# A change to a kernel

A Trainium2 kernel in raw Bass. Each change is traced through the code before it is run; then its result is given, and at the end why.

## The inputs

From the reference program:

~~~python
kernel_name = 'mk_adaln_attn_ffn_d1_seqx_r8_2bda4a'
~~~

The reference program's inputs, by name, type and shape:

~~~text
x: float32 [64, 32, 512]
cond_128: float32 [64, 128]
fside_S_0: float32 [32]
L0_cond_W0: float32 [128, 128]
L0_cond_b0: float32 [128]
L0_cond_W1: float32 [128, 128]
L0_cond_b1: float32 [128]
L0_cond_W2: float32 [128, 8]
L0_cond_b2: float32 [8]
L0_cond_weight: float32 [8, 32, 32, 1]
L0_cond_bias_k: float32 [8, 32]
L0_attn_Wq: float32 [512, 4096]
L0_attn_bq: float32 [4096]
L0_attn_Wk: float32 [512, 4096]
L0_attn_bk: float32 [4096]
L0_attn_Wv: float32 [512, 4096]
L0_attn_bv: float32 [4096]
L0_attn_Wo: float32 [4096, 512]
L0_attn_bo: float32 [512]
L0_attn_gq: float32 [4096]
L0_attn_gk: float32 [4096]
L0_cond2_weight: float32 [32, 8, 9]
L0_cond2_c_weight: float32 [32, 128]
L0_ffn_qweight_t: int8 [512, 512]
L0_ffn_wscale: float32 [512]
L0_ffn_bias: float32 [512]
~~~

## The kernel

This version passes the check below. Parts that the changes do not touch are left out, as marked.

~~~python
from contextlib import ExitStack
import numpy as np
import concourse.bass as bass
from concourse import mybir
BATCH, SEQ, DM = 64, 32, 512
ROWS = BATCH * SEQ
P = 128
QUADS = P // SEQ
GROUPS = ROWS // P
HALVES = 2
HG = GROUPS // HALVES
HROWS = HG * P
CHUNK = 512
CHUNKS = HROWS // CHUNK
HEADS, HD = 32, 128
INNER = HEADS * HD
KT = DM // P
PAIRS = HEADS // 2
PIECE = 2 * KT * HD
NEXP = 8
# ... lines 21 to 24 left out
XW = DM + 2 * PAD
EPS = 1e-6
SCALE = float(HD) ** -0.5
# ... lines 28 to 31 left out
for _name, _n in (("cT", BATCH), ("cTq", BATCH), ("w0", HD), ("w1", HD), ("b0", 1), ("b1", 1), ("w2", NEXP),
                  ("b2", NEXP), ("mix", 2 * SEQ * NEXP), ("ccw", SEQ), ("fside", 1), ("convw", TSETS * SEQ),
                  ("bq", HEADS), ("bk", HEADS), ("bv", HEADS), ("gq", HEADS), ("gk", HEADS)):
    PACK[_name] = slice(_at, _at + _n)
    _at += _n
PACK_COLS = _at
UNITS = PAIRS * HG
PROJ = 4 * HEADS
PIECES = HEADS + 2 * PAIRS
def program(nc, x, pack, rowc, wqk, wv, wo, qw, out):
# ... lines 42 to 46 left out
    x1d = nc.dram_tensor("x1_scratch", (ROWS, DM), f32).ap()
    ctx = ExitStack()
    with ctx:
        def sb(name, shape, dt, stack=ctx):
            return stack.enter_context(nc.sbuf_tensor(name, shape, dt))
        def sem(name):
            return ctx.enter_context(nc.semaphore(name))
        cst = sb("cst", [P, PACK_COLS], f32)
        rows = sb("rows", [P, 3, DM], f32)
        ones = sb("ones", [P, P], f32)
        hc = sb("hc", [P, 5, HEADS], f32)
        hcur = [sb(f"hcur{i}", [P, 5], f32) for i in range(2)]
# ... lines 59 to 64 stand in the diff
            return cst[:, PACK[name]]
        attn = ExitStack()
        hTh = sb("hTh", [P, KT, HROWS], f32r, attn)
        hTl = sb("hTl", [P, KT, HROWS], f32r, attn)
        sc = sb("sc", [P, HEADS * HG * SEQ], f32, attn)
        xin = sc[:, 0:HG * DM]
        prod = sc[:, HG * DM:HG * DM + 4 * 2 * SEQ * NEXP]
        raw = [sb(f"raw{i}", [P, PIECE], f32, attn) for i in range(2)]
        w1h = [sb(f"w1h{i}", [P, PIECE], f32r, attn) for i in range(2)]
        w1l = [sb(f"w1l{i}", [P, PIECE], f32r, attn) for i in range(2)]
# ... lines 75 to 78 left out
        acc = sb("acc", [P, 2, HROWS], f32, attn)
        mean = sb("mean", [P, HG * SEQ + HG], f32, attn)
        rr = sb("rr", [P, HG, SEQ], f32, attn)
        bd = sb("bd", [P, HG, P], f32, attn)
        bdb = sb("bdb", [P, HG, P], f32, attn)
        phase = ExitStack()
        qk = [[sb(f"{n}T{i}", [P, HROWS], f32, phase) for i in range(2)] for n in "qk"]
        sq = [sb(f"sq{i}", [P, CHUNK], f32, phase) for i in range(4)]
        phase.close()
# ... lines 88 to 100 stand in the diff
        smr = sb("smr", [P, 2 * HG], f32, phase)
        phase.close()
        attn.close()
        ffn = ExitStack()
        SL = 4
        xim = [sb(f"xim{i}", [P, QUADS, XW], f32, ffn) for i in range(SL)]
        xg = [sb(f"xg{i}", [P, DM], f32, ffn) for i in range(SL)]
        qwi = sb("qwi", [P, KT, DM], i8, ffn)
        qwb = sb("qwb", [P, KT, DM], bf16, ffn)
# ... lines 110 to 114 left out
        qT = [sb(f"qTr{i}", [P, KT, P], bf16, ffn) for i in range(2)]
        st = [sb(f"st{i}", [P, 4], f32, ffn) for i in range(SL)]
        zz = [sb(f"zz{i}", [P, DM], f32, ffn) for i in range(2)]
        zo = [sb(f"zo{i}", [P, DM], f32, ffn) for i in range(SL)]
        ffn.close()
        ps = ctx.enter_context(nc.psum_tensor("ps", [P, 8, 512], f32))
        s_cst = sem("s_cst")
        s_rows = sem("s_rows")
        s_x = sem("s_x")
        s_raw = [sem("s_raw0"), sem("s_raw1")]
        s_cut = sem("s_cut")
        s_split = sem("s_split")
# ... lines 127 to 132 stand in the diff
        s_att = sem("s_att")
        s_atx = sem("s_atx")
        s_mp = sem("s_mp")
        s_mix = sem("s_mix")
        s_bd = sem("s_bd")
        s_ht = sem("s_ht")
# ... lines 139 to 141 left out
        s_proj = sem("s_proj")
        s_pev = sem("s_pev")
        s_acc = sem("s_acc")
        s_sc = sem("s_sc")
        s_sev = sem("s_sev")
        s_tot = sem("s_tot")
        s_mean = sem("s_mean")
# ... lines 149 to 151 left out
        s_pt = sem("s_pt")
        s_v = sem("s_v")
        s_vev = sem("s_vev")
        s_pv = sem("s_pv")
        s_oh = sem("s_oh")
        s_ol = sem("s_ol")
        s_y = sem("s_y")
        s_ya = sem("s_ya")
        s_x1 = sem("s_x1")
        s_qw = sem("s_qw")
# ... lines 162 to 167 stand in the diff
        s_tr = sem("s_tr")
        s_qT = sem("s_qT")
        s_d = sem("s_d")
        s_xb = sem("s_xb")
# ... lines 172 to 199 stand in the diff
        @block.sync
        def _(sp):
            sp.dma_start(cst[:], pack).then_inc(s_cst, 16)
            xr = x.rearrange("(h g p) n -> h p g n", h=HALVES, p=P)
            x1r = x1d.rearrange("(h g p) n -> h p g n", h=HALVES, p=P)
            xo = xin.rearrange("p (g n) -> p g n", g=HG)
            for h in range(HALVES):
                if h:
                    sp.wait_ge(s_pt, h * PAIRS)
                sp.dma_start(xo, xr[h]).then_inc(s_x, 16)
                for s in range(2):
                    if h:
                        sp.wait_ge(s_split, h * PIECES + s - 1)
                    sp.dma_start(raw[s][:], wqk[s]).then_inc(s_raw[s], 16)
                if h:
                    sp.wait_ge(s_ya, h * UNITS)
                    sp.dma_start(x1r[h - 1], yacc[:]).then_inc(s_x1, 16)
                with sp.Fori(1, HEADS // 2) as i:
                    for s in range(2):
                        sp.wait_ge(s_split, 2 * i + (h * PIECES + s - 1))
                        sp.dma_start(raw[s][:], wqk[bass.ds(2 * i + s, 1)].rearrange("a p n -> p (a n)")
                                     ).then_inc(s_raw[s], 16)
                with sp.Fori(0, PAIRS) as i:
                    for s, w in ((0, wv), (1, wo)):
# ... lines 224 to 253 stand in the diff
        def _(pool):
            pool.dma_start(rows[:], rowc).then_inc(s_rows, 16)
            nc.gpsimd.memset(ones[:], 1.0).then_inc(s_init, 1)
# ... lines 257 to 272 stand in the diff
                              w1h[s], w1l[s])
                def pair(i, s, used):
                    n = h * (PIECES // 2) + HEADS // 2 + 2 * i + s + 1
# ... lines 276 to 286 stand in the diff
                nc.gpsimd.memset(xim[s][:, :, 0:PAD], 0.0)
                last = nc.gpsimd.memset(xim[s][:, :, DM:XW], 0.0)
            last.then_inc(s_fin, 1)
            pool.wait_ge(s_init, 4)
            nc.gpsimd.affine_select(out=ident[:], in_=ident[:], compare_op=ALU.not_equal, fill=1.0, base=0,
# ... lines 292 to 298 stand in the diff
            mm = nc.tensor.matmul
            pe.wait_ge(s_cst, 16)
            mm(ps[:, 4, 0:BATCH], c_("w0"), c_("cT"), start=True, stop=True).then_inc(s_mlp, 1)
            for q in range(QUADS):
                last = mm(ps[32 * q:32 * q + 32, 7, 0:GROUPS], c_("ccw"),
                          c_("cTq")[:, q * GROUPS:(q + 1) * GROUPS], start=True, stop=True,
                          tile_position=(0, 32 * q))
            last.then_inc(s_mlp, 1)
# ... lines 307 to 318 stand in the diff
                    if not first:
                        pe.wait_ge(s_pev, h * PROJ + 4 * i + m - 3)
                    c = m % 2
                    for kt in range(KT):
                        w = slice((m // 2) * KT * HD + kt * HD, (m // 2) * KT * HD + (kt + 1) * HD)
                        for j, (a, b) in enumerate(((w1h, hTh), (w1l, hTh), (w1h, hTl))):
                            last = mm(ps[:, m, :], a[s][:, w], b[:, kt, c * CHUNK:(c + 1) * CHUNK],
                                      start=kt == 0 and j == 0, stop=kt == KT - 1 and j == 2)
                    last.then_inc(s_proj, 1)
            def scores(h, i, s, first):
                pe.wait_ge(s_pev, h * PROJ + 4 * i + 4)
                if not first:
                    pe.wait_ge(s_sev, h * HEADS + i - 1)
                for g in range(HG):
                    for q in range(QUADS):
                        r = slice(g * P + 32 * q, g * P + 32 * q + 32)
# ... lines 335 to 347 stand in the diff
                       start=True, stop=False)
                    for g in range(4):
                        last = mm(ps[:, t % 4, g * P:(g + 1) * P],
                                  xin[:, (4 * c + g) * DM + kt * P:(4 * c + g) * DM + (kt + 1) * P],
# ... lines 352 to 358 stand in the diff
                proj(h, 2, 0, False)
                scores(h, 1, 1, True)
                with pe.Fori(1, HEADS // 2 - 1) as i:
                    proj(h, 2 * i + 1, 1, False)
                    scores(h, 2 * i, 0, False)
                    proj(h, 2 * i + 2, 0, False)
                    scores(h, 2 * i + 1, 1, False)
                proj(h, HEADS - 1, 1, False)
                scores(h, HEADS - 2, 0, False)
# ... lines 368 to 412 stand in the diff
                                          b[s][:, hh * DM:(hh + 1) * DM], start=hh == 0 and j == 0,
                                          stop=hh == 1 and j == 2)
                        last.then_inc(s_y, 1)
                run_units(pe, step)
# ... lines 417 to 423 stand in the diff
                        for q in range(QUADS):
                            last = mm(ps[32 * q:32 * q + 32, k % SL, :],
                                      c_("convw")[:, t * SEQ:(t + 1) * SEQ],
                                      xim[k % SL][:, q, t * TPAR:t * TPAR + DM], start=t == 0,
                                      stop=t == TSETS - 1, tile_position=(0, 32 * q))
                    last.then_inc(s_cv, 1)
                v = k - 2
                if there(i, v):
# ... lines 432 to 435 left out
                        pe.wait_ge(s_fin, 2)
                    for kt in range(KT):
                        last = nc.tensor.transpose(ps[:, 4 + v % 2, 0:256].bitcast(bf16)[:, kt * P:(kt + 1) * P],
                                                   qb[v % 2][:, kt * P:(kt + 1) * P], ident[:])
                    last.then_inc(s_tr, 1)
# ... lines 441 to 449 stand in the diff
                                  stop=kt == KT - 1)
                    last.then_inc(s_d, 1)
            run_groups(pe, group)
        @block.scalar
        def _(act):
            fn = nc.scalar.activation
            act.wait_ge(s_mlp, 1)
            fn(gel1[:], ps[:, 4, 0:BATCH], ACT.Gelu, bias=c_("b0")).then_inc(s_gel, 1)
            act.wait_ge(s_mlp, 3)
# ... lines 459 to 473 stand in the diff
                       ).then_inc(s_hth, 1)
                def evac(i, s, j, first):
                    n = 2 * i + s
                    fn(hcur[s][:], hc[:, :, bass.ds(n, 1)].rearrange("p a o -> p (a o)"), ACT.Copy).then_inc(s_hc, 1)
                    act.wait_ge(s_hc, h * HEADS + n + 1)
                    bq, bk, _, g, gb = (hcur[s][:, j:j + 1] for j in range(5))
                    for m in range(4):
                        c = slice((m % 2) * CHUNK, (m % 2 + 1) * CHUNK)
                        act.wait_ge(s_proj, h * PROJ + 4 * n + m + 1)
                        if not first:
                            act.wait_ge(s_acc, h * PROJ + 4 * n + m - 3)
                        fn(sq[m][:], ps[:, m, :], ACT.Square, bias=bq if m < 2 else bk)
                        if j and m == 0:
                            act.wait_ge(s_sc, h * HEADS + n - 1)
                        if m < 2:
                            fn(qk[0][s][:, c], ps[:, m, :], ACT.Identity, bias=gb, scale=g).then_inc(s_pev, 1)
                        else:
                            fn(qk[1][s][:, c], ps[:, m, :], ACT.Identity, bias=bk).then_inc(s_pev, 1)
# ... lines 492 to 494 left out
                with act.Fori(1, HEADS // 2) as i:
                    evac(i, 0, 1, False)
                    evac(i, 1, 1, False)
                act.wait_ge(s_mean, 3 * h + 2)
                fn(mean[:], mean[:], ACT.Sqrt).then_inc(s_sqrt, 1)
                def exps(i, n):
# ... lines 501 to 531 stand in the diff
                    act.wait_ge(s_cv, n + 1)
                    if k >= 2:
                        act.wait_ge(s_q, 6 * n - 6)
                    fn(yc[k % 2][:], ps[:, k % SL, :], ACT.Identity, bias=convb[:, bass.ds(n, 1)]
                       ).then_inc(s_yc, 1)
                v = k - 2
                if there(i, v):
                    act.wait_ge(s_tr, SL * i + v + 1)
                    if v >= 2:
# ... lines 541 to 547 stand in the diff
            red = nc.vector.tensor_reduce
            dve.wait_ge(s_cst, 16)
            nc.vector.tensor_copy(hc[:, 0:3, :].rearrange("p a n -> p (a n)"),
                                  cst[:, PACK["bq"].start:PACK["bv"].stop])
            tt(hc[:, 3, :], c_("gq"), c_("gk"), ALU.mult).then_inc(s_gs, 1)
            dve.wait_ge(s_gs, 1)
            tt(hc[:, 4, :], hc[:, 3, :], c_("bq"), ALU.mult).then_inc(s_gs, 1)
# ... lines 555 to 562 stand in the diff
            tt(att[:], ps[:, 6, 0:GROUPS * NEXP].rearrange("p (g e) -> p g e", e=NEXP),
               c_("b2").rearrange("p (o e) -> p o e", o=1).to_broadcast([P, GROUPS, NEXP]), ALU.add
               ).then_inc(s_att, 1)
            dve.wait_ge(s_att, 1)
            red(amt[:, 0:GROUPS], att[:], AX, ALU.max).then_inc(s_att, 1)
            dve.wait_ge(s_att, 2)
            tt(att[:], att[:], a3, ALU.subtract).then_inc(s_att, 1)
            dve.wait_ge(s_atx, 1)
            red(amt[:, GROUPS:], att[:], AX, ALU.add).then_inc(s_att, 1)
            dve.wait_ge(s_att, 4)
            nc.vector.reciprocal(amt[:, GROUPS:], amt[:, GROUPS:]).then_inc(s_att, 1)
# ... lines 574 to 580 stand in the diff
                tt(pr, c_("mix").rearrange("p (o m e) -> p o m e", o=1, e=NEXP).to_broadcast([P, 4, 2 * SEQ, NEXP]),
                   att[:, 4 * c:4 * c + 4, :].rearrange("p g (o e) -> p g o e", o=1
                                                        ).to_broadcast([P, 4, 2 * SEQ, NEXP]),
# ... lines 584 to 599 stand in the diff
                        dve.wait_ge(s_pev, h * PROJ + 4 * n + m + 1)
                        if first:
                            nc.vector.tensor_copy(a, sq[m][:]).then_inc(s_acc, 1)
                        else:
                            dve.wait_ge(s_acc, h * PROJ + 4 * n + m - 3)
                            tt(a, a, sq[m][:], ALU.add).then_inc(s_acc, 1)
                def score_out(n, s):
                    dve.wait_ge(s_sc, h * HEADS + n + 1)
                    ts(sc[:, bass.ds(n * HG * SEQ, HG * SEQ)], ps[:, S0 + s, 0:HG * SEQ], 1.0, None, ALU.mult
                       ).then_inc(s_sev, 1)
                squares(0, True)
                with dve.Fori(0, HEADS // 2 - 1) as i:
# ... lines 612 to 615 left out
                squares(HEADS - 1, False)
                score_out(HEADS - 2, 0)
                score_out(HEADS - 1, 1)
                dve.wait_ge(s_tot, h + 1)
                mk = mean[:, 0:HG * SEQ].rearrange("p (g j) -> p g j", j=SEQ)
                for c in range(CHUNKS):
# ... lines 622 to 630 stand in the diff
                stt(rr[:], mk, SCALE,
                    mean[:, HG * SEQ:].rearrange("p (g o) -> p g o", o=1).to_broadcast([P, HG, SEQ]),
                    ALU.mult, ALU.mult).then_inc(s_mean, 1)
                dve.wait_ge(s_mean, 3 * h + 3)
                def softmax(i, n, part):
# ... lines 636 to 642 stand in the diff
                           rr[:].rearrange("p (o g) j -> p o (g j)", o=1).to_broadcast([P, 2, HG * SEQ]), ALU.mult
                           ).then_inc(s_sm, 1)
                    elif part == 1:
                        dve.wait_ge(s_sm, b + 1)
                        red(smx[:], sma[:], AX, ALU.max).then_inc(s_sm, 1)
                    elif part == 2:
                        dve.wait_ge(s_sm, b + 2)
                        tt(sma[:], sma[:], smx[:].rearrange("p (g o) -> p g o", o=1).to_broadcast(wide),
                           ALU.subtract).then_inc(s_sm, 1)
                    elif part == 4:
                        dve.wait_ge(s_exp, h * PAIRS + 2 * i + n + 1)
                        red(smr[:], smb[:], AX, ALU.add).then_inc(s_sm, 1)
                    elif part == 5:
                        dve.wait_ge(s_sm, b + 4)
                        nc.vector.reciprocal(smr[:], smr[:]).then_inc(s_sm, 1)
                        dve.wait_ge(s_sm, b + 5)
                        tt(sma[:], smb[:], smr[:].rearrange("p (g o) -> p g o", o=1).to_broadcast(wide),
# ... lines 660 to 683 stand in the diff
                        softmax(i, k // HG + 1, k % HG)
                run_units(dve, step)
            def group(i, k):
                if there(i, k):
                    n = SL * i + k
# ... lines 689 to 693 left out
                    ts(guarded, am, 1.0 / QMAX, 1e-12, ALU.mult, ALU.max).then_inc(s_q, 1)
                    ts(isc, am, 1.0 / QMAX, None, ALU.mult)
# ... lines 696 to 698 left out
                    ts(b[:], a[:], inv, QMAX, ALU.mult, ALU.min).then_inc(s_q, 1)
                    dve.wait_ge(s_q, 6 * n + 4)
                    ts(qr[k % 2][:], b[:], -QMAX, ROUND, ALU.max, ALU.add).then_inc(s_q, 1)
# ... lines 702 to 704 left out
                    ts(qb[k % 2][:], qr[k % 2][:], -ROUND, None, ALU.add).then_inc(s_q, 1)
                w = k - 3
                if there(i, w):
                    n = SL * i + w
                    dve.wait_ge(s_d, n + 1)
                    stt(zz[w % 2][:], ps[:, 6 + w % 2, :], st[w % SL][:, 3:4], rows[:, 1, :], ALU.mult, ALU.mult
# ... lines 711 to 717 stand in the diff
def kernel(x, cond_128, fside_S_0, L0_cond_W0, L0_cond_b0, L0_cond_W1, L0_cond_b1, L0_cond_W2, L0_cond_b2,
           L0_cond_weight, L0_cond_bias_k, L0_attn_Wq, L0_attn_bq, L0_attn_Wk, L0_attn_bk, L0_attn_Wv, L0_attn_bv,
           L0_attn_Wo, L0_attn_bo, L0_attn_gq, L0_attn_gk, L0_cond2_weight, L0_cond2_c_weight, L0_ffn_qweight_t,
           L0_ffn_wscale, L0_ffn_bias):
    import concourse.bacc as bacc
# ... lines 723 to 727 left out
    a[:, PACK["cTq"]] = c.reshape(GROUPS, QUADS, CD).transpose(2, 1, 0).reshape(CD, BATCH)
# ... lines 729 to 732 left out
    a[:, PACK["w2"]] = L0_cond_W2
    a[:, PACK["b2"]] = np.asarray(L0_cond_b2)[None, :]
    mix = np.zeros((SEQ, 2 * SEQ, NEXP), f)
    mix[:, 0:SEQ] = np.asarray(L0_cond_weight)[..., 0].transpose(2, 1, 0)
    mix[0, SEQ:] = np.asarray(L0_cond_bias_k).T
    a[:, PACK["mix"]] = np.tile(mix.reshape(SEQ, -1), (QUADS, 1))
    a[:, PACK["ccw"]] = np.asarray(L0_cond2_c_weight).T
    a[:, PACK["fside"]] = np.tile(np.asarray(fside_S_0), QUADS)[:, None]
    w = np.asarray(L0_cond2_weight)
    per = w.shape[1]
    conv = np.zeros((TPAR, SEQ, TSETS, SEQ), f)
    for t in range(TAPS):
        for o in range(SEQ):
# ... lines 746 to 748 left out
    for n, v in (("bq", L0_attn_bq), ("bk", L0_attn_bk), ("bv", L0_attn_bv), ("gq", L0_attn_gq), ("gk", L0_attn_gk)):
        a[:, PACK[n]] = np.asarray(v).reshape(HEADS, HD).T
    rowc = np.ascontiguousarray(np.broadcast_to(
        np.stack([np.asarray(v) for v in (L0_attn_bo, L0_ffn_wscale, L0_ffn_bias)])[None], (P, 3, DM)))
    wqk = np.stack([np.asarray(v).reshape(KT, P, HEADS, HD).transpose(2, 1, 0, 3) for v in (L0_attn_Wq, L0_attn_Wk)],
                   axis=2).reshape(HEADS, P, PIECE)
    wv = np.asarray(L0_attn_Wv).reshape(KT, P, PAIRS, 2 * HD).transpose(2, 1, 0, 3).reshape(PAIRS, P, PIECE)
    wo = np.asarray(L0_attn_Wo).reshape(PAIRS, 2, HD, DM).transpose(0, 2, 1, 3).reshape(PAIRS, P, PIECE)
    qw = np.ascontiguousarray(np.asarray(L0_ffn_qweight_t).reshape(KT, P, DM).transpose(1, 0, 2)).view(np.int32)
    arrays = {"x": np.asarray(x).reshape(ROWS, DM), "pack": a, "rowc": rowc, "wqk": wqk, "wv": wv, "wo": wo,
              "qw": qw.reshape(P, KT * DM // 4)}
# ... lines 760 to 766 left out
    return r.results[0]["out"].reshape(BATCH, SEQ, DM)
~~~

## The check

Each version is built for the chip and then run in the instruction-level simulator with its race detector on. The run must end, and the outputs must be finite and agree with the reference within bounds. A version can fail by a data race, a semaphore race, a deadlock, NaN or inf, wrong values, a read of memory that it has not written, or a refusal by the build. The simulator fills memory that was never written with NaN and refuses most reads of bytes that still belong to an earlier tile. The race detector takes semaphore waits and drains, with what follows from them, as order. Queue order serves between TensorE's matmuls and transposes, except in the row-tile case below; on another engine it does not order a compute instruction's write after an earlier compute instruction's read, whatever the distance. It also counts as data races, when nothing orders them, two engines on one PSUM bank and 32-partition quadrant, reads included; two matmuls from different row tiles of one tiling mode into one bank and quadrant; and two Pool instructions in which different Q7 cores both read or both write the same 16 partitions, the cores being counted from each operand's start partition. A wait on an engine's compute instruction covers its earlier compute instructions. Most reads of SBUF or PSUM bytes last written under another tensor's name are refused, padding included.

## Change 1, to the kernel above

~~~diff
--- before.py
+++ after.py
@@ -59,6 +59,7 @@
         convb = sb("convb", [P, GROUPS], f32)
         att = sb("att", [P, GROUPS, NEXP], f32)
         amt = sb("amt", [P, 2 * GROUPS], f32)
+        bvp = [sb(f"bvp{i}", [P, 2], f32) for i in range(2)]
         mixT = sb("mixT", [P, GROUPS, 2 * SEQ], f32)
         yacc = sb("yacc", [P, HG, DM], f32)
         def c_(name):
@@ -88,13 +89,13 @@
         phase = ExitStack()
         gel1 = sb("gel1", [P, BATCH], f32, phase)
         gel2 = sb("gel2", [P, BATCH], f32, phase)
-        gel2r = sb("gel2r", [P, BATCH, SEQ], f32, phase)
+        gw = sb("gw", [P, BATCH, NEXP], f32, phase)
         phase.close()
         phase = ExitStack()
-        vt = [sb(f"vt{i}", [P, 2 * HD], f32, phase) for i in range(2)]
+        vt = [sb(f"vt{i}", [P, 2 * HD], f32, phase) for i in range(4)]
         oh = [sb(f"oh{i}", [P, 2, P], f32r, phase) for i in range(2)]
         ol = [sb(f"ol{i}", [P, 2, P], f32r, phase) for i in range(2)]
-        pt = [sb(f"pt{i}", [P, 2, HG, SEQ], f32, phase) for i in range(2)]
+        pt = [sb(f"pt{i}", [P, 2, HG, P], f32, phase) for i in range(2)]
         sma = sb("sma", [P, 2 * HG, SEQ], f32, phase)
         smb = sb("smb", [P, 2 * HG, SEQ], f32, phase)
         smx = sb("smx", [P, 2 * HG], f32, phase)
@@ -127,6 +128,7 @@
         s_init = sem("s_init")
         s_gs = sem("s_gs")
         s_hc = sem("s_hc")
+        s_bv = sem("s_bv")
         s_mlp = sem("s_mlp")
         s_gel = sem("s_gel")
         s_rep = sem("s_rep")
@@ -162,6 +164,8 @@
         s_fin = sem("s_fin")
         s_qwb = sem("s_qwb")
         s_xim = [sem(f"s_xim{i}") for i in range(SL)]
+        s_xg = [sem(f"s_xg{i}") for i in range(SL)]
+        s_ptz = sem("s_ptz")
         s_cv = sem("s_cv")
         s_yc = sem("s_yc")
         s_q = sem("s_q")
@@ -172,28 +176,29 @@
         s_z = sem("s_z")
         s_zo = sem("s_zo")
         s_out = [sem(f"s_out{i}") for i in range(SL)]
-        V0, Y0, S0, O0 = 0, 2, 4, 4
+        VB, Y0, S0, O0 = (0, 1, 6, 7), 2, 4, 4
         def rnd(t):
             return t.bitcast(f32)
-        LOOPS = PAIRS // 2 - 1
+        FILL, TURN = 6, 2 * HG
+        TURNS = PAIRS // 2 - 1
         def run_units(eng, step):
-            for k in range(3):
+            for k in range(FILL):
                 step(0, k)
-            with eng.Fori(0, LOOPS) as i:
-                for k in range(3, 2 * HG + 3):
+            with eng.Fori(0, TURNS) as i:
+                for k in range(FILL, FILL + TURN):
                     step(i, k)
-            for k in range(3, 2 * HG + 2):
-                step(LOOPS, k)
+            for k in range(FILL, TURN + 4):
+                step(TURNS, k)
         def live(i, k):
-            return k >= 0 and not (isinstance(i, int) and 16 * i + k >= UNITS)
+            return k >= 0 and not (isinstance(i, int) and TURN * i + k >= UNITS)
         def run_groups(eng, step):
-            for k in range(SL):
+            for k in range(2 * SL - 1):
                 step(0, k)
-            with eng.Fori(0, GROUPS // SL - 1) as i:
-                for k in range(SL, 2 * SL):
+            with eng.Fori(0, GROUPS // SL - 2) as i:
+                for k in range(2 * SL - 1, 3 * SL - 1):
                     step(i, k)
-            for k in range(SL, 2 * SL - 1):
-                step(GROUPS // SL - 1, k)
+            for k in range(2 * SL - 1, 3 * SL - 1):
+                step(GROUPS // SL - 2, k)
         def there(i, k):
             return k >= 0 and not (isinstance(i, int) and SL * i + k >= GROUPS)
         block = ctx.enter_context(nc.Block())
@@ -224,30 +229,22 @@
                         sp.wait_ge(s_split, 2 * i + (h * PIECES + HEADS + s - 1))
                         sp.dma_start(raw[s][:], w[bass.ds(i, 1)].rearrange("a p n -> p (a n)")
                                      ).then_inc(s_raw[s], 16)
-            sp.wait_ge(s_ya, HALVES * UNITS)
-            sp.dma_start(x1r[HALVES - 1], yacc[:]).then_inc(s_x1, 16)
-            rowg = x1d.rearrange("(g p) n -> g p n", p=P)
             chan = x1d.rearrange("(g q i) n -> g i q n", q=QUADS, i=SEQ)
-            outg = out.rearrange("(g p) n -> g p n", p=P)
             def load(g, s):
                 for t in range(TPAR):
                     sp.dma_start(xim[s][32 * t:32 * t + 32, :, PAD - t:PAD - t + DM],
                                  chan[bass.ds(g, 1)].rearrange("a i q n -> i (a q) n")).then_inc(s_xim[s], 16)
-                sp.dma_start(xg[s][:], rowg[bass.ds(g, 1)].rearrange("a p n -> p (a n)")).then_inc(s_xim[s], 16)
             sp.wait_ge(s_fin, 1)
-            sp.wait_ge(s_x1, 16 * HALVES)
+            sp.wait_ge(s_x1, 16)
             for s in range(SL):
                 load(s, s)
+            sp.wait_ge(s_ya, HALVES * UNITS)
+            sp.dma_start(x1r[HALVES - 1], yacc[:]).then_inc(s_x1, 16)
+            sp.wait_ge(s_x1, 16 * HALVES)
             with sp.Fori(0, GROUPS // SL - 1) as i:
                 for s in range(SL):
-                    sp.wait_ge(s_zo, SL * i + s + 1)
-                    sp.dma_start(outg[bass.ds(SL * i + s, 1)].rearrange("a p n -> p (a n)"), zo[s][:]
-                                 ).then_inc(s_out[s], 16)
+                    sp.wait_ge(s_cv, SL * i + s + 1)
                     load(SL * i + s + SL, s)
-            for s in range(SL):
-                sp.wait_ge(s_zo, GROUPS - SL + s + 1)
-                sp.dma_start(outg[GROUPS - SL + s], zo[s][:]).then_inc(s_out[s], 16)
-            sp.wait_ge(s_x1, 16 * HALVES)
             for s in range(SL):
                 sp.wait_ge(s_out[s], 16 * (GROUPS // SL))
         @block.gpsimd
@@ -257,16 +254,17 @@
             nc.gpsimd.memset(bd[:], 0.0).then_inc(s_init, 1)
             nc.gpsimd.memset(bdb[:], 0.0).then_inc(s_init, 1)
             def split(h, k, s, n, used, hi, lo):
-                pool.wait_ge(*used)
+                if used:
+                    pool.wait_ge(*used)
                 pool.wait_ge(s_raw[s], 16 * n)
                 nc.gpsimd.tensor_tensor(hi[:], raw[s][:], ones[:, 0:1].to_broadcast([P, PIECE]), ALU.mult
                                         ).then_inc(s_cut, 1)
                 pool.wait_ge(s_cut, h * PIECES + k + 1)
                 nc.gpsimd.tensor_tensor(lo[:], raw[s][:], rnd(hi[:]), ALU.subtract).then_inc(s_split, 1)
             pool.wait_ge(s_init, 3)
-            with pool.Fori(0, HALVES) as h:
+            for h in range(HALVES):
                 for s in range(2):
-                    split(h, s, s, h * (PIECES // 2) + 1, (s_proj, h * PROJ), w1h[s], w1l[s])
+                    split(h, s, s, h * (PIECES // 2) + 1, h and (s_proj, h * PROJ), w1h[s], w1l[s])
                 with pool.Fori(1, HEADS // 2) as i:
                     for s in range(2):
                         split(h, 2 * i + s, s, h * (PIECES // 2) + i + 1, (s_proj, h * PROJ + 8 * i + 4 * (s - 1)),
@@ -276,11 +274,15 @@
                     split(h, HEADS + 4 * i + 2 * s, 0, n, used, wvh[s], wvl[s])
                     split(h, HEADS + 4 * i + 2 * s + 1, 1, n, used, woh[s], wol[s])
                 for s in range(2):
-                    pair(0, s, (s_y, h * UNITS))
+                    pair(0, s, h and (s_y, h * UNITS))
+                pool.wait_ge(s_sc, h * HEADS + HEADS)
+                pool.wait_ge(s_acc, h * PROJ + PROJ)
+                for s in range(2):
+                    nc.gpsimd.memset(pt[s][:], 0.0).then_inc(s_ptz, 1)
                 with pool.Fori(1, PAIRS // 2) as i:
                     for s in range(2):
                         pair(i, s, (s_y, h * UNITS + 2 * HG * i + HG * (s - 1)))
-            pool.wait_ge(s_ya, HALVES * UNITS)
+            pool.wait_ge(s_v, HALVES * UNITS)
             pool.wait_ge(s_pt, HALVES * PAIRS)
             nc.gpsimd.memset(ident[:], 0.0).then_inc(s_init, 1)
             for s in range(SL):
@@ -292,7 +294,7 @@
                                     pattern=[[-1, P]], channel_multiplier=1).then_inc(s_fin, 1)
             with pool.Fori(0, GROUPS // SL) as i:
                 for s in range(SL):
-                    pool.wait_ge(s_xim[s], 80 * i + 80)
+                    pool.wait_ge(s_xg[s], 16 * i + 16)
                     nc.gpsimd.tensor_tensor(xg[s][:], xg[s][:], rows[:, 2, :], ALU.add).then_inc(s_xb, 1)
         @block.tensor
         def _(pe):
@@ -307,12 +309,12 @@
             pe.wait_ge(s_gel, 1)
             mm(ps[:, 5, 0:BATCH], c_("w1"), gel1[:], start=True, stop=True).then_inc(s_mlp, 1)
             pe.wait_ge(s_rep, 1)
-            for g in range(GROUPS):
-                last = mm(ps[:, 6, g * NEXP:(g + 1) * NEXP],
-                          gel2r[:, QUADS * g:QUADS * g + QUADS, :].rearrange("p b j -> p (b j)"), c_("w2"),
-                          start=True, stop=True)
+            pe.wait_ge(s_init, 3)
+            for q in range(QUADS):
+                last = mm(ps[32 * q:32 * q + 32, 6, 0:GROUPS * NEXP], ones[:, 0:32],
+                          gw[:].rearrange("p (g q) e -> p q g e", q=QUADS)[:, q], start=True, stop=True,
+                          tile_position=(0, 32 * q))
             last.then_inc(s_mlp, 1)
-            pe.wait_ge(s_init, 3)
             def proj(h, i, s, first):
                 pe.wait_ge(s_split, h * PIECES + i + 1)
                 for m in range(4):
@@ -335,13 +337,15 @@
                         last = mm(ps[32 * q:32 * q + 32, S0 + s, g * SEQ:(g + 1) * SEQ], qk[0][s][:, r],
                                   qk[1][s][:, r], start=True, stop=True, tile_position=(0, 32 * q))
                 last.then_inc(s_sc, 1)
-            with pe.Fori(0, HALVES) as h:
+            for h in range(HALVES):
                 pe.wait_ge(s_x, 16 * h + 16)
-                pe.wait_ge(s_bd, h + 1)
-                pe.wait_ge(s_ya, h * UNITS)
-                pe.wait_ge(s_vev, h * UNITS)
+                if h:
+                    pe.wait_ge(s_ya, h * UNITS)
+                    pe.wait_ge(s_vev, h * UNITS)
                 for t in range(2 * KT):
                     c, kt = t // KT, t % KT
+                    if kt == 0:
+                        pe.wait_ge(s_bd, CHUNKS * h + c + 1)
                     if t >= 4:
                         pe.wait_ge(s_htl, h * 2 * KT + t - 3)
                     mm(ps[:, t % 4, :], ones[:], bdb[:, 4 * c:4 * c + 4, :].rearrange("p g r -> p (g r)"),
@@ -352,7 +356,8 @@
                                   bd[:, 4 * c + g, :], start=False, stop=g == 3)
                     last.then_inc(s_ht, 1)
                 pe.wait_ge(s_htl, h * 2 * KT + 2 * KT)
-                pe.wait_ge(s_ol, h * UNITS)
+                if h:
+                    pe.wait_ge(s_ol, h * UNITS)
                 proj(h, 0, 0, True)
                 proj(h, 1, 1, False)
                 scores(h, 0, 0, True)
@@ -368,45 +373,44 @@
                 scores(h, HEADS - 1, 1, False)
                 pe.wait_ge(s_acc, h * PROJ + PROJ)
                 for c in range(CHUNKS):
-                    mm(ps[:, 6 + c, :], ones[:], acc[:, 1, c * CHUNK:(c + 1) * CHUNK], start=True, stop=True)
+                    pe.wait_ge(s_sev, h * HEADS + HEADS - 1 + c)
+                    mm(ps[:, S0 + c, :], ones[:], acc[:, 1, c * CHUNK:(c + 1) * CHUNK], start=True, stop=True)
                 for g in range(HG):
-                    last = mm(ps[:, 2, g:g + 1], acc[:, 0, g * P:(g + 1) * P], ones[:, 0:1], start=True, stop=True)
+                    last = mm(ps[:, 3, g:g + 1], acc[:, 0, g * P:(g + 1) * P], ones[:, 0:1], start=True, stop=True)
                 last.then_inc(s_tot, 1)
                 def step(i, k):
                     if live(i, k):
                         s, g = (k // HG) % 2, k % HG
                         if g == 0:
                             pe.wait_ge(s_split, h * PIECES + HEADS + 4 * i + 2 * (k // HG) + 1)
-                        if k >= 2:
-                            pe.wait_ge(s_vev, h * UNITS + 16 * i + k - 1)
+                        if k >= 4:
+                            pe.wait_ge(s_vev, h * UNITS + TURN * i + k - 3)
                         for kt in range(KT):
                             w = slice(kt * 2 * HD, (kt + 1) * 2 * HD)
                             for j, (a, b) in enumerate(((hTh, wvh), (hTl, wvh), (hTh, wvl))):
-                                last = mm(ps[:, V0 + k % 2, 0:2 * HD], a[:, kt, g * P:(g + 1) * P], b[s][:, w],
+                                last = mm(ps[:, VB[k % 4], 0:2 * HD], a[:, kt, g * P:(g + 1) * P], b[s][:, w],
                                           start=kt == 0 and j == 0, stop=kt == KT - 1 and j == 2)
                         last.then_inc(s_v, 1)
-                    if k >= 1 and live(i, k - 1):
-                        u = k - 1
+                    u = k - 3
+                    if live(i, u):
                         s, g = (u // HG) % 2, u % HG
-                        pe.wait_ge(s_vev, h * UNITS + 16 * i + u + 1)
-                        pe.wait_ge(s_ol, h * UNITS + 16 * i + u)
+                        pe.wait_ge(s_vev, h * UNITS + TURN * i + u + 1)
+                        if u >= 2:
+                            pe.wait_ge(s_ol, h * UNITS + TURN * i + u - 1)
                         if g == 0:
                             pe.wait_ge(s_pt, h * PAIRS + 2 * i + u // HG + 1)
                         for hh in range(2):
-                            for q in range(QUADS):
-                                r = slice(32 * q, 32 * q + 32)
-                                last = mm(ps[:, O0 + q, hh * SEQ:(hh + 1) * SEQ],
-                                          vt[u % 2][r, hh * HD:(hh + 1) * HD], pt[s][r, hh, g, :],
-                                          start=True, stop=True, tile_position=(32 * q, 0))
+                            last = mm(ps[:, O0 + u % 2, hh * P:(hh + 1) * P], vt[u % 4][:, hh * HD:(hh + 1) * HD],
+                                      pt[s][:, hh, g, :], start=True, stop=True)
                         last.then_inc(s_pv, 1)
-                    if k >= 2 and live(i, k - 2):
-                        u = k - 2
+                    u = k - 4
+                    if live(i, u):
                         s, g = (u // HG) % 2, u % HG
                         if g == 0:
                             pe.wait_ge(s_split, h * PIECES + HEADS + 4 * i + 2 * (u // HG) + 2)
-                        pe.wait_ge(s_ol, h * UNITS + 16 * i + u + 1)
-                        if u:
-                            pe.wait_ge(s_ya, h * UNITS + 16 * i + u - 1)
+                        pe.wait_ge(s_ol, h * UNITS + TURN * i + u + 1)
+                        if u >= 2:
+                            pe.wait_ge(s_ya, h * UNITS + TURN * i + u - 1)
                         for hh in range(2):
                             for j, (a, b) in enumerate(((oh, woh), (ol, woh), (oh, wol))):
                                 last = mm(ps[:, Y0 + u % 2, :], a[u % 2][:, hh, :],
@@ -417,7 +421,7 @@
             def group(i, k):
                 if there(i, k):
                     n = SL * i + k
-                    pe.wait_ge(s_xim[k % SL], 80 * i + 80 * (k // SL) + 80)
+                    pe.wait_ge(s_xim[k % SL], 64 * i + 64 * (k // SL) + 64)
                     if k >= SL:
                         pe.wait_ge(s_yc, n - 3)
                     for t in range(TSETS):
@@ -441,9 +445,9 @@
                 w = k - 3
                 if there(i, w):
                     pe.wait_ge(s_qT, SL * i + w + 1)
-                    if w:
+                    if w >= 2:
                         pe.wait_ge(s_z, SL * i + w - 1)
-                    else:
+                    elif w == 0:
                         pe.wait_ge(s_qwb, 1)
                     for kt in range(KT):
                         last = mm(ps[:, 6 + w % 2, :], qT[w % 2][:, kt, :], qwb[:, kt, :], start=kt == 0,
@@ -459,15 +463,20 @@
             fn(gel2[:], ps[:, 5, 0:BATCH], ACT.Gelu, bias=c_("b1")).then_inc(s_gel, 1)
             act.wait_ge(s_att, 3)
             fn(att[:], att[:], ACT.Exp).then_inc(s_atx, 1)
-            with act.Fori(0, HALVES) as h:
+            def blocks(h):
                 act.wait_ge(s_init, 3)
-                act.wait_ge(s_mix, 2 * h + 2)
-                act.wait_ge(s_ht, h * 2 * KT)
-                for j, t in enumerate((bd, bdb)):
-                    for q in range(QUADS):
-                        r = slice(32 * q, 32 * q + 32)
-                        last = fn(t[r, :, r], mixT[r, bass.ds(h * HG, HG), j * SEQ:(j + 1) * SEQ], ACT.Copy)
-                last.then_inc(s_bd, 1)
+                if h:
+                    act.wait_ge(s_ht, h * 2 * KT)
+                for c in range(CHUNKS):
+                    act.wait_ge(s_mix, CHUNKS * h + c + 1)
+                    for j, t in enumerate((bd, bdb)):
+                        for q in range(QUADS):
+                            r = slice(32 * q, 32 * q + 32)
+                            last = fn(t[r, 4 * c:4 * c + 4, r],
+                                      mixT[r, h * HG + 4 * c:h * HG + 4 * c + 4, j * SEQ:(j + 1) * SEQ], ACT.Copy)
+                    last.then_inc(s_bd, 1)
+            blocks(0)
+            for h in range(HALVES):
                 for t in range(2 * KT):
                     act.wait_ge(s_ht, h * 2 * KT + t + 1)
                     fn(hTh[:, t % KT, (t // KT) * CHUNK:(t // KT + 1) * CHUNK], ps[:, t % 4, :], ACT.Copy
@@ -501,31 +510,45 @@
                     act.wait_ge(s_sm, h * 6 * PAIRS + 12 * i + 6 * n + 3)
                     fn(smb[:], sma[:], ACT.Exp).then_inc(s_exp, 1)
                 exps(0, 0)
+                if h + 1 < HALVES:
+                    blocks(h + 1)
                 def step(i, k):
                     if live(i, k):
-                        act.wait_ge(s_v, h * UNITS + 16 * i + k + 1)
-                        if k >= 2:
-                            act.wait_ge(s_pv, h * UNITS + 16 * i + k - 1)
-                        fn(vt[k % 2][:], ps[:, V0 + k % 2, 0:2 * HD], ACT.Copy).then_inc(s_vev, 1)
+                        act.wait_ge(s_v, h * UNITS + TURN * i + k + 1)
+                        if k >= 4:
+                            act.wait_ge(s_pv, h * UNITS + TURN * i + k - 3)
+                        fn(vt[k % 4][:], ps[:, VB[k % 4], 0:2 * HD], ACT.Copy).then_inc(s_vev, 1)
                     if live(i, k) and k % HG == 3 and live(i, k + HG):
                         exps(i, k // HG + 1)
-                    if k >= 1 and live(i, k - 1):
-                        u = k - 1
-                        act.wait_ge(s_cst, 16)
-                        act.wait_ge(s_pv, h * UNITS + 16 * i + u + 1)
+                    u = k - 3
+                    if live(i, u):
+                        s = (u // HG) % 2
+                        if u % HG == 0:
+                            fn(bvp[s][:], hc[:, 2, bass.ds(4 * i + 2 * (u // HG), 2)], ACT.Copy).then_inc(s_bv, 1)
+                            act.wait_ge(s_bv, h * PAIRS + 2 * i + u // HG + 1)
+                        act.wait_ge(s_pv, h * UNITS + TURN * i + u + 1)
                         if u >= 2:
-                            act.wait_ge(s_y, h * UNITS + 16 * i + u - 1)
+                            act.wait_ge(s_y, h * UNITS + TURN * i + u - 1)
                         for hh in range(2):
-                            last = fn(oh[u % 2][:, hh, :].rearrange("p (q r) -> p q r", q=QUADS),
-                                      ps[:, O0:O0 + QUADS, hh * SEQ:(hh + 1) * SEQ], ACT.Identity,
-                                      bias=c_("bv")[:, bass.ds(4 * i + 2 * (u // HG) + hh, 1)])
+                            last = fn(oh[u % 2][:, hh, :], ps[:, O0 + u % 2, hh * P:(hh + 1) * P], ACT.Identity,
+                                      bias=bvp[s][:, hh:hh + 1])
                         last.then_inc(s_oh, 1)
                 run_units(act, step)
             act.wait_ge(s_ya, HALVES * UNITS)
             act.dma_start(qwi[:].rearrange("p k n -> p (k n)").bitcast(i32), qw).then_inc(s_qw, 16)
             act.wait_ge(s_qw, 16)
             fn(qwb[:], qwi[:], ACT.Copy).then_inc(s_qwb, 1)
+            rowg = x1d.rearrange("(g p) n -> g p n", p=P)
+            outg = out.rearrange("(g p) n -> g p n", p=P)
             def group(i, k):
+                u = k - SL
+                if there(i, u):
+                    act.wait_ge(s_zo, SL * i + u + 1)
+                    act.dma_start(outg[bass.ds(SL * i + u, 1)].rearrange("a p n -> p (a n)"), zo[u % SL][:]
+                                  ).then_inc(s_out[u % SL], 16)
+                if there(i, k):
+                    act.dma_start(xg[k % SL][:], rowg[bass.ds(SL * i + k, 1)].rearrange("a p n -> p (a n)")
+                                  ).then_inc(s_xg[k % SL], 16)
                 if there(i, k):
                     n = SL * i + k
                     act.wait_ge(s_cst, 16)
@@ -541,7 +564,10 @@
                         act.wait_ge(s_d, SL * i + v - 1)
                     fn(qT[v % 2][:].rearrange("p k r -> p (k r)"), ps[:, 4 + v % 2, 0:256].bitcast(bf16),
                        ACT.Copy).then_inc(s_qT, 1)
+            act.wait_ge(s_x1, 16 * HALVES)
             run_groups(act, group)
+            act.wait_ge(s_zo, GROUPS)
+            act.dma_start(outg[GROUPS - 1], zo[(GROUPS - 1) % SL][:]).then_inc(s_out[(GROUPS - 1) % SL], 16)
         @block.vector
         def _(dve):
             tt, ts, stt = nc.vector.tensor_tensor, nc.vector.tensor_scalar, nc.vector.scalar_tensor_tensor
@@ -555,8 +581,9 @@
             dve.wait_ge(s_mlp, 2)
             ts(convb[:], ps[:, 7, 0:GROUPS], c_("fside"), None, ALU.add)
             dve.wait_ge(s_gel, 2)
-            nc.vector.tensor_copy(gel2r[:], gel2[:].rearrange("p (b o) -> p b o", o=1).to_broadcast([P, BATCH, SEQ])
-                                  ).then_inc(s_rep, 1)
+            tt(gw[:], gel2[:].rearrange("p (b o) -> p b o", o=1).to_broadcast([P, BATCH, NEXP]),
+               c_("w2").rearrange("p (o e) -> p o e", o=1).to_broadcast([P, BATCH, NEXP]), ALU.mult
+               ).then_inc(s_rep, 1)
             a3 = amt[:, 0:GROUPS].rearrange("p (g o) -> p g o", o=1).to_broadcast([P, GROUPS, NEXP])
             r3 = amt[:, GROUPS:].rearrange("p (g o) -> p g o", o=1).to_broadcast([P, GROUPS, NEXP])
             dve.wait_ge(s_mlp, 4)
@@ -574,7 +601,7 @@
             dve.wait_ge(s_att, 5)
             tt(att[:], att[:], r3, ALU.mult).then_inc(s_att, 1)
             dve.wait_ge(s_att, 6)
-            for c in range(GROUPS // 4):
+            def mixing(c):
                 pr = prod.rearrange("p (g m e) -> p g m e", g=4, e=NEXP)
                 if c:
                     dve.wait_ge(s_mix, c)
@@ -584,16 +611,22 @@
                    ALU.mult).then_inc(s_mp, 1)
                 dve.wait_ge(s_mp, c + 1)
                 red(mixT[:, 4 * c:4 * c + 4, :], pr, AX, ALU.add).then_inc(s_mix, 1)
+            for c in range(CHUNKS):
+                mixing(c)
             dve.wait_ge(s_rows, 16)
-            with dve.Fori(0, HALVES) as h:
+            for h in range(HALVES):
                 for t in range(2 * KT):
                     dve.wait_ge(s_hth, h * 2 * KT + t + 1)
                     d = (slice(None), t % KT, slice((t // KT) * CHUNK, (t // KT + 1) * CHUNK))
                     tt(hTl[d], ps[:, t % 4, :], rnd(hTh[d]), ALU.subtract).then_inc(s_htl, 1)
-                dve.wait_ge(s_x1, 16 * h)
+                if h:
+                    dve.wait_ge(s_x1, 16 * h)
                 dve.wait_ge(s_x, 16 * h + 16)
                 tt(yacc[:], xin.rearrange("p (g n) -> p g n", g=HG),
                    rows[:, 0:1, :].to_broadcast([P, HG, DM]), ALU.add).then_inc(s_yi, 1)
+                if h == 0:
+                    for c in range(CHUNKS, HALVES * CHUNKS):
+                        mixing(c)
                 def squares(n, first):
                     for m in range(4):
                         a = acc[:, m // 2, (m % 2) * CHUNK:(m % 2 + 1) * CHUNK]
@@ -622,9 +655,9 @@
                     for q in range(QUADS):
                         r = slice(32 * q, 32 * q + 32)
                         ts(mk[r, 4 * c:4 * c + 4, :],
-                           ps[r, 6 + c, :].rearrange("p (g r) -> p g r", g=4)[:, :, r],
+                           ps[r, S0 + c, :].rearrange("p (g r) -> p g r", g=4)[:, :, r],
                            1.0 / INNER, EPS, ALU.mult, ALU.add)
-                ts(mean[:, HG * SEQ:], ps[:, 2, 0:HG], 1.0 / INNER, EPS, ALU.mult, ALU.add).then_inc(s_mean, 1)
+                ts(mean[:, HG * SEQ:], ps[:, 3, 0:HG], 1.0 / INNER, EPS, ALU.mult, ALU.add).then_inc(s_mean, 1)
                 dve.wait_ge(s_mean, 3 * h + 1)
                 nc.vector.reciprocal(mean[:], mean[:]).then_inc(s_mean, 1)
                 dve.wait_ge(s_sqrt, h + 1)
@@ -636,7 +669,8 @@
                     b = h * 6 * PAIRS + 12 * i + 6 * n
                     wide = [P, 2 * HG, SEQ]
                     if part == 0:
-                        dve.wait_ge(s_pt, h * PAIRS + 2 * i + n)
+                        if h or n:
+                            dve.wait_ge(s_pt, h * PAIRS + 2 * i + n)
                         tt(sma[:].rearrange("p (a g) j -> p a (g j)", a=2),
                            sc[:, bass.ds((2 * i + n) * 2 * HG * SEQ, 2 * HG * SEQ)
                               ].rearrange("p (a m) -> p a m", a=2),
@@ -660,24 +694,27 @@
                            ALU.mult).then_inc(s_sm, 1)
                     elif part == 6:
                         dve.wait_ge(s_sm, b + 6)
-                        nc.vector.transpose(pt[n % 2][:].rearrange("p a g i -> p (a g i)"),
-                                            sma[:].rearrange("p g j -> p (g j)")).then_inc(s_pt, 1)
+                        if n < 2:
+                            dve.wait_ge(s_ptz, 2 * h + 2)
+                        for q in range(QUADS):
+                            r = slice(32 * q, 32 * q + 32)
+                            last = nc.vector.transpose(pt[n % 2][r, :, :, r].rearrange("p a g i -> p (a g) i"),
+                                                       sma[r, :, :])
+                        last.then_inc(s_pt, 1)
                 for part in range(7):
                     softmax(0, 0, part)
                 def step(i, k):
-                    if k >= 1 and live(i, k - 1):
-                        u = k - 1
-                        dve.wait_ge(s_oh, h * UNITS + 16 * i + u + 1)
+                    u = k - 3
+                    if live(i, u):
+                        dve.wait_ge(s_oh, h * UNITS + TURN * i + u + 1)
                         for hh in range(2):
-                            last = stt(ol[u % 2][:, hh, :].rearrange("p (q r) -> p q r", q=QUADS),
-                                       ps[:, O0:O0 + QUADS, hh * SEQ:(hh + 1) * SEQ],
+                            last = stt(ol[u % 2][:, hh, :], ps[:, O0 + u % 2, hh * P:(hh + 1) * P],
                                        c_("bv")[:, bass.ds(4 * i + 2 * (u // HG) + hh, 1)],
-                                       rnd(oh[u % 2][:, hh, :]).rearrange("p (q r) -> p q r", q=QUADS),
-                                       ALU.add, ALU.subtract)
+                                       rnd(oh[u % 2][:, hh, :]), ALU.add, ALU.subtract)
                         last.then_inc(s_ol, 1)
-                    if k >= 2 and live(i, k - 2):
-                        u = k - 2
-                        dve.wait_ge(s_y, h * UNITS + 16 * i + u + 1)
+                    u = k - 4
+                    if live(i, u):
+                        dve.wait_ge(s_y, h * UNITS + TURN * i + u + 1)
                         tt(yacc[:, u % HG, :], yacc[:, u % HG, :], ps[:, Y0 + u % 2, :], ALU.add
                            ).then_inc(s_ya, 1)
                     if live(i, k) and live(i, k + HG - k % HG):
@@ -711,7 +748,7 @@
                         ).then_inc(s_z, 1)
                     dve.wait_ge(s_z, n + 1)
                     dve.wait_ge(s_xb, n + 1)
-                    if w >= SL or not isinstance(i, int):
+                    if w >= SL:
                         dve.wait_ge(s_out[w % SL], 16 * i + 16 * (w // SL))
                     tt(zo[w % SL][:], zz[w % 2][:], xg[w % SL][:], ALU.add).then_inc(s_zo, 1)
             run_groups(dve, group)
~~~

### Trace

1. The hunks, in order.
- Allocations: `bvp` is new. `gel2r` becomes `gw`. `vt` goes from 2 to 4 slots. `pt` grows to [P,2,HG,P].
- Semaphores `s_bv`, `s_xg` and `s_ptz` are added. PSUM map: `VB, Y0, S0, O0 = (0, 1, 6, 7), 2, 4, 4` is replaced by `VB, Y0, S0, O0 = (0, 1, 6, 7), 2, 6...`; step 2 reads this line exactly.
- `run_units` and `run_groups` get a deeper skew: FILL 6, TURN 16, and groups of 7 then 4.
- Sync queue: the `xg` loads and output stores move to the scalar queue. First-half `xim` loads start earlier.
- Pool: `h` is unrolled, `pt` is zeroed, and the wait before `xim` becomes `s_v`.
- PE: the w2 product goes through `gw`, `s_bd` is counted per chunk, the totals move to `S0 + c` and bank 3, V uses four banks, and PV is one matmul per head.
- ACT: `blocks(h)`, four `vt` slots, `bvp`, and the DMAs.
- DVE: `gw`, `mixing` is split, mean reads `S0 + c`, transposes go into diagonal blocks, and `ol` reads one bank.

2. Correction to the map in step 1. The removed line is `V0, Y0, S0, O0 = 0, 2, 4, 4`, and the added text prints as `VB, Y0, S0, O0 = (0, 1, 6, 7), 2, 4, 4`. Unpacked, VB = banks 0, 1, 6, 7; Y0 = 2 (banks 2, 3); S0 = 4 (banks 4, 5); O0 = 4 (banks 4, 5). So S0 is 4, and scores, totals and O share banks 4 and 5, while of these users V alone uses 6 and 7. 3. Are the score and totals banks safe? The totals write bank `S0 + c`, 4 then 5, after `pe.wait_ge(s_sev, h * HEADS + HEADS - 1 + c)`: 31 means scores 30 have left bank 4, and 32 means scores 31 have left bank 5. PV u = 0 next writes bank 4, but first waits `s_pt`, whose transposes follow the mean reads on DVE. In h = 1, scores reuse banks 4 and 5 after `pe.wait_ge(s_ol, h * UNITS)`. The bank 3 sum is written after `s_pev` covers ACT. Y u = 1 waits `s_ol` at 2, after DVE's mean. Nothing is left open here.

4. The unit pipeline, by count. FILL covers k = 0..5, trip i = 0 covers 6..21, trip 6 covers 102..117, and the tail i = 7 covers 118..131, so u = k - 4 ends at 127.
- V k = 4 waits `s_vev` at 1, so bank 0 is free. `vt[0]` is rewritten after `s_pv` reaches 1.
- PV u = 2 waits `s_ol` at 1; `oh` u = 2 waits `s_y` at 1; Y u = 2 waits `s_ya` at 1. Each reuses a slot of depth 2.
- Softmax: pair 1 has parts 0..5 in FILL and part 6 at k = 6. Pair 15 ends in the tail at k = 6. After `exps(0, 0)` for pair 0, `exps` runs once per pair at k % 8 = 3.

5. Is `pt` zero off the diagonal, and is its memory free? Pool waits `s_sc` at 32 and `s_acc` at 128 in half 0 before `memset(pt[s][:], 0.0)`, which covers the readers of `qk` and `sq`. DVE waits `s_ptz` at 2h + 2 before the first transpose into each slot. Later transposes rewrite only the diagonal blocks. Every byte PE reads is therefore written under the name `pt`.

6. Space: the third phase is 4 + 2 + 2 + 16 + 2 + 2 KiB plus 128 bytes, against 24 KiB for `qk` and `sq`, so growth is about 4 KiB. The full total depends on left-out lines and cannot be formed.

7. `bd` and mixing. `blocks(0)` takes `s_mix` 1 and 2, and PE waits `s_bd` 1 and 2. `blocks(1)` waits `s_ht` at 8, then `s_mix` 3 and 4, and PE h = 1 waits 3 and 4. The later `mixing` uses `prod`, columns 4096..6143 of `sc`. Scores n = 16 onward overwrite those, after the `s_acc` → ACT → PE → `s_sc` chain has covered the reduction.

8. `gw`: DVE multiplies by w2, and four ones-matmuls in column tiles sum over 128 partitions into bank 6, each in its own quadrant. All have one row tile. Reader and writer are joined by `s_rep` and `s_mlp` 4.

9. The FFN start. The removed block held `sp.wait_ge(s_ya, HALVES * UNITS)` ahead of every `load`. Which waits relied on it? Now sync does `sp.wait_ge(s_fin, 1)`, `sp.wait_ge(s_x1, 16)`, then `load(s, s)` for s = 0..3, and only afterwards waits `s_ya` at 256. Pool's `s_fin` rests on `s_v` 256 and `s_pt` 32, no longer on `s_ya`. For SBUF this is reasoned: `xim` covers hT and early `sc`, whose last readers are PE's V and DVE's part 0.

10. PSUM at that boundary. PE's last Y work: u = 126 writes bank 2 and u = 127 writes bank 3. The wait at u = 127 is `s_ya` ≥ 128 + 126 = 254, so units 126 and 127 of half 1 may still be unread by `tt(yacc[:, u % HG, :], yacc[:, u % HG, :], ps[:, Y0 + u % 2, :], ALU.add`.

After `run_units(pe, step)` comes `group` directly. At k = 0, 1, 2, 3 the convolution waits only `pe.wait_ge(s_xim[k % SL], 64 * i + 64 * (k // SL) + 64)`, since `s_yc` needs k >= SL. It writes `ps[32 * q:32 * q + 32, k % SL, :]`: bank 2 at k = 2 and bank 3 at k = 3. The other PE work at k = 2 (v = 0) comes after that convolution in program order.

Does any chain bring `s_ya` 255 or 256 to PE? `s_xim` 64 comes from loads behind `s_fin` and the first-half `s_x1` 16. `s_fin` comes from `s_v` and `s_pt`. ACT's `s_ya` wait feeds `qwb` and through it reaches PE only at w = 0, k = 3, after the convolution. None does. In the kernel before the change, each load stood behind `s_ya` 256.

So PE writes banks 2 and 3 with no order after DVE's reads of units 126 and 127. The Trainium skill's PSUM page says two engines on one bank and quadrant at once collide and that the hardware does not arbitrate; the check counts the unordered pair as a race.

11. The remaining FFN counts. Groups run 0..6, 7..10, 11..14, then 15..18 in the tail. `xg` slot reuse follows `s_zo` for group k - 4; `zo` reuse waits `s_out` 16i + 16 for w = 4..7; group 15 is stored after the loop. `s_xim` reloads follow `s_cv`. No cycle appears.

12. Weighing: the pipeline, the bank map and the zeroed `pt` hold in the printed lines. The moved loads remove the only order between the last two Y reads and the convolution's writes to banks 2 and 3. No earlier fault was found on the way there, and the missing order does not depend on timing. The forecast is a data race reported on PSUM bank 2 or 3 between TensorE and VectorE.

Verdict before the run: it fails with a data race (chance of passing: 7 in 100).

### Result

The version failed with a data race.

~~~text
PsumBankConflict: PSUM bank conflict (core 0): PE WRITE(ps) and the earlier DVE READ(ps) both use PSUM bank 2, partitions 0-31, and nothing orders them: the earlier instruction is DVE instruction #1466 and engine PE is only synchronized with DVE instructions through #1465.
Prior Instruction I-6084 : DVE TensorTensor wait:S[s_y]>=255 out=[dt.float32@yacc_set+3072:[[4096, 128], [1, 512]]] in=[dt.float32@yacc_set+3072:[[4096, 128], [1, 512]], dt.float32@ps_set+1024:[[4096, 128], [1, 512]]] op=AluOpType.add  update:S[s_ya]++1
Current Instruction I-3533 :  PE Matmult wait:S[s_xim2]>=64 out=[dt.float32@ps_set+1024:[[4096, 32], [1, 512]]] in=[dt.float32@xim2_set:[[2080, 128], [1, 512]], dt.float32@cst_set+947:[[1203, 128], [1, 32]]] start_tensor_calc=True stop_tensor_calc=False tile_size=(128, 32) tile_position=(0, 0) 
~~~

## Trying a fix

Step 10 already found this: DVE #1466, waiting `s_y` 255, is unit 126's yacc add reading bank 2; the PE matmul behind `s_xim2` 64 is `group` at k = 2. PE needs `s_ya` 256 before k = 2, which also covers bank 3 at k = 3.

~~~diff
--- before.py
+++ after.py
@@ -425,4 +425,6 @@
                     if k >= SL:
                         pe.wait_ge(s_yc, n - 3)
+                    if k == 2:
+                        pe.wait_ge(s_ya, HALVES * UNITS)
                     for t in range(TSETS):
                         for q in range(QUADS):
~~~

Both final yacc reads finish before bank 2 or 3 is rewritten. Banks 0 and 1 need no such wait, because the last PV work already waited for `s_vev`. k equals 2 only in the first seven steps, and the last `s_ya` increments need only Y matmuls already issued, so no deadlock follows. The early loads stay. The risk left is a hidden fault in the FFN loop, likely in slot waits on left-out lines, now that the skew is deeper. Chance of passing: 85 in 100.

The patched version passed the check.

The run confirms the order for bank 2 in the simulator; the patched version was not run on a chip. The patch cures the fault. It orders slightly more than bank 2 needs: count 255 would serve there, so k = 2 also waits for unit 127's add. Convolutions k = 0 and 1 and the early loads may still run ahead. The forecast's risk in slot waits was a guess at left-out lines, and no second fault showed.

## Why change 1 failed

The rule that decides is that of one PSUM bank and quadrant used by two engines with nothing between them. The Trainium skill's PSUM page says that the hardware does not arbitrate, so a chip can collide, or overwrite the unread sum (not run). Before the change every `load` stood behind `sp.wait_ge(s_ya, HALVES * UNITS)`, so `s_xim` brought PE the release of the banks together with the data.

The trace in hindsight. The trace's forecast was right. Step 10 decided it, by finding that no wait up to the k = 2 convolution carries `s_ya` 255 or 256 to PE. Its extension to bank 3, "no order after DVE's reads of units 126 and 127", which step 12 repeats, is doubtful: the k = 2 transposes read `qb`, written by DVE after unit 127's add, so their wait, in left-out lines, likely orders k = 3. The patched version's wait covers both banks in any case.

Step 1's "`2, 6...`" misquoted `2, 4, 4`; step 2 corrected it. Step 9's "`xim` covers hT and early `sc`" assumed the placement, but it fits the sizes: with stacks laid in order, four slots take 4 × 8320 = 33280 bytes, while `hTh` and `hTl` take 2 × 16384 = 32768, so `xim` likely ends 512 bytes inside `sc`.

To carry over. When loads are moved ahead of a wait, list what the load's semaphore carried to its consumer beyond the loaded bytes. Here that includes the release of the PSUM bank the consumer writes, checked against the last reader's count.
